# A change to a kernel

A Trainium2 kernel in Tile. Each change is traced through the code before it is run; then its result is given, and at the end why.

## The inputs

The reference program's inputs, by name, type and shape:

~~~text
x: float32 [8, 96, 64, 64]
L0_conv_in_proj_w: float32 [384, 96]
L0_conv_conv_w: float32 [192, 1, 4]
L0_conv_conv_b: float32 [192]
L0_conv_x_proj_w: float32 [38, 192]
L0_conv_dt_proj_w: float32 [192, 6]
L0_conv_dt_proj_b: float32 [192]
L0_conv_A_log: float32 [192, 16]
L0_conv_D: float32 [192]
L0_conv_out_proj_w: float32 [96, 192]
L0_conv_ln_gamma: float32 [96]
L0_conv_ln_beta: float32 [96]
L1_attn_Wqkv: float32 [96, 288]
L1_attn_bqkv: float32 [288]
L1_attn_Wff: float32 [96, 96]
L1_attn_bff: float32 [96]
L1_ffn_W1: float32 [384, 96]
L1_ffn_b1: float32 [384]
L1_ffn_W2: float32 [96, 384]
L1_ffn_b2: float32 [96]
~~~

## The kernel

This version passes the check below. Parts that the changes do not touch are left out, as marked.

~~~python
from contextlib import ExitStack
import concourse.bass as bass
import concourse.tile as tile
from concourse import mybir
from concourse.masks import make_identity
from concourse._compat import with_exitstack
F32 = mybir.dt.float32
F32R = mybir.dt.float32r
F16 = mybir.dt.float16
F8 = mybir.dt.float8e5
AF = mybir.ActivationFunctionType
ALU = mybir.AluOpType
C = 96
NS = 16
NJ = 3
NG = 4
NU = NJ * NG * 2
T = 512
# ... lines 19 to 50 stand in the diff
    ctx: ExitStack,
    tc: tile.TileContext,
    x: bass.AP,
    in_proj_w: bass.AP,
    conv_w: bass.AP,
    conv_b: bass.AP,
    x_proj_w: bass.AP,
    dt_proj_w: bass.AP,
    dt_proj_b: bass.AP,
    A_log: bass.AP,
    D: bass.AP,
    out_proj_w: bass.AP,
    ln_gamma: bass.AP,
    ln_beta: bass.AP,
    Wqkv: bass.AP,
    bqkv: bass.AP,
    Wff: bass.AP,
    bff: bass.AP,
    W1: bass.AP,
    b1: bass.AP,
    W2: bass.AP,
    b2: bass.AP,
    out: bass.AP,
):
    nc = tc.nc
    B, _, L = x.shape
    NP = B // 2
    NCH = L // T
    PSUM = bass.MemoryType.PSUM
    const = ctx.enter_context(tc.tile_pool(name="const", bufs=1))
    p1 = ctx.enter_context(tc.tile_pool(name="p1", bufs=1))
    p2 = ctx.enter_context(tc.tile_pool(name="p2", bufs=2))
# ... lines 83 to 93 stand in the diff
        nc.gpsimd.affine_select(
            out=t, in_=t, pattern=[[-size, n], [0, size]], compare_op=ALU.is_ge,
            fill=0.0, base=0, channel_multiplier=1,
        )
        nc.gpsimd.affine_select(
            out=t, in_=t, pattern=[[size, n], [0, size]], compare_op=ALU.is_ge,
            fill=0.0, base=size - 1, channel_multiplier=-1,
        )
        return t.rearrange("p n s -> p (n s)")
    groups = blocks("groups", 3, 32, 1.0)
    heads = blocks("heads", 16, 6, 0.25)
    sel = const.tile([128, NG, 2, 128], F32R, name="sel")
    for g in range(NG):
        for b in range(2):
            sn = p2.tile([128, NG, 32], F32, tag="hs", name="sn", bufs=3)
            for q in range(2):
                rows = slice(64 + 32 * q, 96 + 32 * q)
                nc.vector.memset(sn[rows], 1.0)
                nc.gpsimd.affine_select(
                    out=sn[rows], in_=sn[rows], pattern=[[-1, NG], [0, 32]],
                    compare_op=ALU.is_equal, fill=0.0, base=-(16 * b + 4 * g),
                    channel_multiplier=1,
                )
            nc.vector.tensor_copy(sel[64:128, g, b], sn[64:128].rearrange("p n e -> p (n e)"))
    ssum = const.tile([128, 32], F32, name="ssum")
    for n in range(NG):
        rows = slice(32 * n, 32 * n + 32)
        nc.vector.tensor_copy(ssum[rows], ident[rows, rows])
    gamma = const.tile([128, C], F32, name="gamma")
    nc.sync.dma_start(gamma, ln_gamma.unsqueeze(0).to_broadcast([128, C]))
    idb = const.tile([C + 1, C], F32, name="idb")
    nc.vector.tensor_copy(idb[0:C], ident[0:C, 0:C])
    nc.sync.dma_start(idb[C : C + 1], ln_beta.unsqueeze(0))
    xr = const.tile([C + 1, 2, T], F32, name="xr")
    nc.vector.memset(xr[C : C + 1], 1.0)
    cb = const.tile([128, NJ], F32, name="cb")
    dtb = const.tile([128, NJ], F32, name="dtb")
    dvec = const.tile([128, NJ], F32, name="dvec")
    aneg = const.tile([128, 2 * NJ, NG], F32, name="aneg")
    b1q = const.tile([128, 3], F32, name="b1q")
    b2q = const.tile([C, 1], F32, name="b2q")
    cw = const.tile([C, 2, 4], F32, name="cw")
    with nc.allow_non_contiguous_dma(reason="small per-channel vectors"):
        for h in range(2):
            rows = slice(64 * h, 64 * h + 64)
            nc.scalar.dma_start(cb[rows], conv_b.rearrange("(j p) -> p j", p=64))
# ... lines 140 to 150 stand in the diff
    nc.scalar.activation(aneg, aneg, AF.Exp)
    nc.vector.tensor_scalar_mul(aneg, aneg, -1.0)
    wk = const.tile([C, 4, 2 * C], F32, name="wk")
    wz = const.tile([C, 2 * C], F32, name="wz")
    xpT = const.tile([128, NJ, C], F32, name="xpT")
    dtT = const.tile([2 * RANK, NJ, 128], F32, name="dtT")
    woT = const.tile([128, NJ, C], F32, name="woT")
    dd = const.tile([128, NJ, 128], F32, name="dd")
    wqkv = const.tile([C + 1, 3 * C], F32, name="wqkv")
    wqT = const.tile([C, C + 1], F32, name="wqT")
    wff = const.tile([C, C], F32, name="wff")
    bffr = const.tile([C + 1, C], F32, name="bffr")
    w1T = const.tile([C, HID], F8, name="w1T")
    w2T = const.tile([128, 3, C], F8, name="w2T")
    nc.sync.dma_start(wqkv[0:C], Wqkv)
    nc.sync.dma_start(wqkv[C : C + 1], bqkv.unsqueeze(0))
    nc.sync.dma_start(wff, Wff)
    nc.sync.dma_start(bffr[C : C + 1], bff.unsqueeze(0))
    def passing(shape, name):
        return p2.tile(shape, F32, tag="pr", name=name, bufs=4)
    wn = passing([C, 4, C], "wn")
    nc.sync.dma_start(wn, in_proj_w.rearrange("(g p) c -> p g c", p=C))
    for k in range(4):
        ps = psum()
        for g in range(2):
            ws = p2.tile([C, C], F32, tag="hs", name="ws", bufs=3)
            nc.vector.tensor_scalar_mul(ws, wn[:, g, :], cw[:, g, k : k + 1])
            nc.tensor.transpose(ps[0:C, g * C : (g + 1) * C], ws, ident[0:C, 0:C])
        nc.vector.tensor_copy(wk[:, k, :], ps[0:C, 0 : 2 * C])
    ps = psum()
    for g in range(2):
        nc.tensor.transpose(ps[0:C, g * C : (g + 1) * C], wn[:, 2 + g, :], ident[0:C, 0:C])
    nc.vector.tensor_copy(wz, ps[0:C, 0 : 2 * C])
    xn = passing([C, NJ, 128], "xn")
    nc.vector.memset(xn, 0.0)
    dn = passing([128, NJ, 2 * RANK], "dn")
    nc.vector.memset(dn, 0.0)
    xsrc = x_proj_w.rearrange("r (j e) -> r j e", e=64)
    with nc.allow_non_contiguous_dma(reason="small weights"):
        for h in range(2):
            cols = slice(64 * h, 64 * h + 64)
            for to, of, n in ((0, 0, RANK), (32, RANK, NS), (64, RANK + NS, NS)):
                nc.sync.dma_start(
                    xn[to + n * h : to + n * h + n, :, cols], xsrc[of : of + n]
                )
            nc.scalar.dma_start(
                dn[cols, :, RANK * h : RANK * h + RANK],
                dt_proj_w.rearrange("(j p) r -> p j r", p=64),
            )
    for j in range(NJ):
        ps = psum()
        nc.tensor.transpose(ps[:, 0:C], xn[:, j, :], ident[0:C, 0:C])
        nc.tensor.transpose(ps[0 : 2 * RANK, C : C + 128], dn[:, j, :], ident)
        nc.vector.tensor_copy(xpT[:, j, :], ps[:, 0:C])
        nc.vector.tensor_copy(dtT[:, j, :], ps[0 : 2 * RANK, C : C + 128])
        nc.vector.tensor_scalar_mul(dd[:, j, :], ident, dvec[:, j : j + 1])
    on = passing([C, NJ, 2, 64], "on")
    for h in range(2):
        nc.sync.dma_start(on[:, :, h, :], out_proj_w.rearrange("c (j e) -> c j e", e=64))
    ps = psum()
    for j in range(NJ):
        nc.tensor.transpose(
            ps[:, j * C : (j + 1) * C], on[:, j].rearrange("p h e -> p (h e)"),
            ident[0:C, 0:C],
        )
    nc.vector.tensor_copy(woT.rearrange("p j c -> p (j c)"), ps[:, 0 : NJ * C])
    ps = psum()
    nc.tensor.transpose(ps[0:C, 0 : C + 1], wqkv[:, 0:C], ident[0 : C + 1, 0 : C + 1])
    nc.vector.tensor_copy(wqT, ps[0:C, 0 : C + 1])
    w1n = passing([128, 3, C], "w1n")
    nc.sync.dma_start(w1n, W1.rearrange("(m p) c -> p m c", p=128))
    ps = psum()
    for m in range(3):
        nc.tensor.transpose(ps[0:C, m * 128 : (m + 1) * 128], w1n[:, m, :], ident)
    nc.vector.tensor_copy(w1T, ps[0:C, 0:HID], saturate=False)
    w2n = passing([C, HID], "w2n")
    nc.sync.dma_start(w2n, W2)
    ps = psum()
    for m in range(3):
        nc.tensor.transpose(
            ps[:, m * C : (m + 1) * C], w2n[:, m * 128 : (m + 1) * 128], ident[0:C, 0:C]
        )
    nc.vector.tensor_copy(
        w2T.rearrange("p m c -> p (m c)"), ps[:, 0 : 3 * C], saturate=False
    )
    b8 = p2.tile([128, 4], F8, tag="qT", name="b8")
    nc.vector.tensor_copy(b8[:, 0:3], b1q, saturate=False)
    nc.vector.tensor_copy(b8[0:C, 3:4], b2q, saturate=False)
    nc.vector.tensor_copy(b1q, b8[:, 0:3])
# ... lines 240 to 250 stand in the diff
        nmr = p2.tile([128, n], F32, tag=f"nm{tag}", name="nm")
        st = p2.tile([128, n, 6], F32, tag=f"st{tag}", name="st")
        for i in range(n):
            nc.vector.bn_stats(st[:, i, :], src[:, i, :])
        for i in range(n):
            nc.vector.bn_aggr(mv[:, i, :], st[:, i, :])
        nc.gpsimd.tensor_scalar_mul(nmr, mv[:, :, 0], -1.0)
        rsqrt(rstd, mv[:, :, 1], 1e-5)
        nc.gpsimd.tensor_mul(nmr, nmr, rstd)
        return rstd, nmr
    def normalise(dst, src, norm, q):
# ... lines 262 to 310 stand in the diff
        h = 3 if c else 0
        if not c:
            nc.vector.memset(t[:, :, 0:3], 0.0)
        nc.sync.dma_start(
            t[:, :, 3 - h : T + 3],
            x[2 * p : 2 * p + 2, :, c * T - h : (c + 1) * T].rearrange("b c t -> c b t"),
        )
        x_next[p, c] = t
    def chain_p(p, c, s, after):
        rstd, nmr = gn[p]
        xt = x_next.pop((p, c))
        u = p1.tile([C, 2, T + 3], F32, tag="u", name="u")
        for b in range(2):
            nc.scalar.activation(
                u[:, b, :], xt[:, b, :], AF.Identity,
                bias=nmr[:, b : b + 1], scale=rstd[:, b : b + 1],
            )
        if c == 0:
            nc.vector.memset(u[:, :, 0:3], 0.0)
# ... lines 330 to 344 stand in the diff
                nc.tensor.matmul(
                    ps[64 * b : 64 * b + 64, :], lhsT=wz[:, 64 * j : 64 * j + 64],
# ... lines 347 to 375 stand in the diff
        nc.scalar.copy(dbl, ps[0:64, :])
# ... lines 377 to 411 stand in the diff
            for n in range(NG):
                nc.sync.dma_start(
                    t[32 * n : 32 * n + 32],
                    s[of][:, j, :].rearrange("(q e) t -> e q t", e=32),
                )
    def rows_b(s, g):
        t = s["b", g] = p2.tile([128, 2, T], F32, tag="bb", name="bb", bufs=NG)
        for n in range(NG):
            nc.sync.dma_start(
                t[32 * n : 32 * n + 32],
                s["bd"].rearrange("(b n) t -> n b t", b=2)[NG * g + n]
                .unsqueeze(0)
                .to_broadcast([32, 2, T]),
            )
    def where(u):
        return u // (2 * NG), (u // 2) % NG, u % 2
    def products_b(s, u):
        j, g, b = where(u)
        dbu = s["dbu", u] = p2.tile([128, 2, T], F32, tag="dbu", name="dbu", bufs=AHEAD + 1)
        nc.gpsimd.tensor_mul(
            dbu, s["du", j][:, 2 * b : 2 * b + 2, :],
            s["b", g][:, b, :].unsqueeze(1).to_broadcast([128, 2, T]),
# ... lines 434 to 440 stand in the diff
    def decay(s, u, h):
        j, g, b = where(u)
        da = s["da", u, h] = ps_all.tile([128, T], F32, tag="da", name="da", bufs=2)
        nc.scalar.activation(
            da, s["dl", j][:, 2 * b + h, :], AF.Exp, scale=aneg[:, 2 * j + h, g : g + 1]
        )
# ... lines 447 to 457 stand in the diff
                q = 64 * b + 32 * h
                nc.tensor.matmul(
# ... lines 460 to 467 stand in the diff
            return (s, v) if v < NU else (nxt, v - NU)
        if u:
            nc.scalar.copy(state["new"][:, u - 1, :], s.pop(("hs", u - 1))[:, :, T - 1])
        else:
            if prev is not None:
# ... lines 473 to 489 stand in the diff
            products_b(to, v)
        hs = s["hs", u] = p2.tile([128, 2, T], F32, tag="hs", name="hs", bufs=3)
        dbu = s.pop(("dbu", u))
        to, v = at(u + 1)
        for h in range(2):
            nc.vector.tensor_tensor_scan(
                hs[:, h, :], s.pop(("da", u, h)), dbu[:, h, :],
                0.0 if first else state["last"][:, u, h : h + 1], ALU.mult, ALU.add,
            )
# ... lines 499 to 524 stand in the diff
                nc.tensor.matmul(
                    ps[:, k * C : (k + 1) * C], lhsT=xr[:, b, k * 128 : (k + 1) * 128], rhs=idb,
# ... lines 527 to 559 stand in the diff
        norm = norm_stats(x1, 2 * NK, "x")
# ... lines 561 to 571 stand in the diff
                t = t1e[:, b * NK + k, :]
                nc.tensor.matmul(
                    ps[0 : C + 1, 0 : C + 1], lhsT=t, rhs=t, start=(k == 0), stop=(k == NK - 1)
                )
            return ps[0 : C + 1, 0 : C + 1]
        def collect(b, ps):
            if c == 0:
                nc.vector.tensor_copy(gram[p][:, b, :], ps)
            else:
# ... lines 581 to 589 stand in the diff
        kept[p, c] = (x1d, t1d)
# ... lines 591 to 630 stand in the diff
        x2 = p2.tile([128, NK, C], F32, tag=of_x2 or f"x2{b}", name="x2", bufs=bufs)
        tp = p2.tile([128, NK, C + 1], F32, tag=of_t1 or f"tp{b}", name="tp", bufs=bufs)
        nc.sync.dma_start(tp, t1d[:, blk, :])
        nc.sync.dma_start(x2, x1d[:, blk, :])
        yield
        ps = psum(bank)
        for k in range(NK):
            nc.tensor.transpose(ps[0 : C + 1, k * 128 : (k + 1) * 128], tp[:, k, :], ident)
        yield
        tT = p2.tile([C + 1, T], F32, tag="rows", name="tT")
        nc.scalar.copy(tT, ps[0 : C + 1, :])
        yield
        ps = psum(bank)
        for k in range(NK):
            nc.tensor.matmul(
                ps[:, k * C : (k + 1) * C], lhsT=tT[:, k * 128 : (k + 1) * 128],
                rhs=attn_w[p][:, b, :], start=True, stop=True,
            )
        yield
        x2f = x2.rearrange("p k c -> p (k c)")
# ... lines 651 to 656 stand in the diff
        yield
        ps = psum(bank)
        for k in range(NK):
            nc.tensor.transpose(ps[0:C, k * 128 : (k + 1) * 128], o2[:, k, :], ident)
        yield
        qT = p2.tile([C, T], F8, tag="qT", name="qT")
        nc.scalar.activation(qT, ps[0:C, :], AF.Copy, saturate=False)
        yield
        h8 = []
        h16 = []
        def hidden(m):
            ps = psum(bank)
            nc.tensor.matmul(
                ps, lhsT=w1T[:, m * 128 : (m + 1) * 128], rhs=qT, start=True, stop=True
            )
            return ps
        def rounded(m, ps):
            h16.append(p2.tile([128, T], F16, tag="h16", name="h16"))
            nc.scalar.copy(h16[m], ps)
# ... lines 676 to 684 stand in the diff
        rounded(0, ps)
        ps = hidden(1)
        yield
        rounded(1, ps)
        relu(0)
        ps = hidden(2)
        yield
        rounded(2, ps)
        relu(1)
        yield
        relu(2)
        yield
        ps = psum(bank)
        for m in range(3):
            nc.tensor.matmul(
                ps[0:C, :], lhsT=w2T[:, m, :], rhs=h8[0][:, m, :], start=(m == 0), stop=(m == 2)
            )
# ... lines 702 to 708 stand in the diff
        yield
        res = p2.tile([C, T], F32, tag="rows", name="res")
        nc.vector.tensor_add(res, ps[0:C, :], y16)
        nc.sync.dma_start(out[2 * p + b, :, c * T : (c + 1) * T], res)
    chunks = [(p, c) for p in range(NP) for c in range(NCH)]
    slots = [{} for _ in chunks]
# ... lines 715 to 721 stand in the diff
    for g in range(NG):
# ... lines 723 to 753 stand in the diff
            running[name] = gen
        if next(running[name], "end") == "end":
            del running[name]
    def run_out(gens, lag=0):
        waiting, gens, turn = list(gens), [], 0
        while waiting or gens:
            while waiting and turn >= 0:
                gens.append(waiting.pop(0))
                turn -= lag
            gens = [g for g in gens if next(g, "end") != "end"]
            turn += 1
    with tc.manual_schedule():
        for u in range(AHEAD):
            products_b(slots[0], u)
        for h in range(2):
            decay(slots[0], 0, h)
        rows_c(slots[0], 0)
        for i, (p, c) in enumerate(chunks):
            s = slots[i]
            prev = slots[i - 1] if i else None
            nxt = slots[i + 1] if i + 1 < N else None
            def steps(u):
                if u == 0:
                    spread(s, 1)
                if u == 2 * NG:
                    spread(s, 2)
# ... lines 780 to 804 stand in the diff
    "L0_conv_conv_w",
    "L0_conv_conv_b",
    "L0_conv_x_proj_w",
    "L0_conv_dt_proj_w",
    "L0_conv_dt_proj_b",
    "L0_conv_A_log",
    "L0_conv_D",
    "L0_conv_out_proj_w",
    "L0_conv_ln_gamma",
    "L0_conv_ln_beta",
    "L1_attn_Wqkv",
    "L1_attn_bqkv",
    "L1_attn_Wff",
    "L1_attn_bff",
    "L1_ffn_W1",
    "L1_ffn_b1",
    "L1_ffn_W2",
    "L1_ffn_b2",
]
def kernel(**inputs):
    import numpy as _np
    import concourse.bacc as _bacc
    import concourse.tile as _tile
    from concourse import mybir as _mybir
    from concourse.bass_utils import run_bass_kernel_spmd as _run
    nc = _bacc.Bacc("TRN2", target_bir_lowering=False, num_devices=1)
    shape = inputs["x"].shape
    flat = (shape[0], shape[1], shape[2] * shape[3])
    arrays, args = {}, []
    for name in _INS:
# ... lines 835 to 838 left out
        args.append(
            nc.dram_tensor(
                f"in_{name}_dram", a.shape, _mybir.dt.from_np(a.dtype), kind="ExternalInput"
            ).ap()
        )
    args.append(nc.dram_tensor("out_0_dram", flat, _mybir.dt.float32, kind="ExternalOutput").ap())
# ... lines 845 to 847 left out
    return r.results[0]["out_0_dram"].reshape(shape)
~~~

## The check

Each version is built for the chip and then run in the instruction-level simulator with its race detector on. The run must end, and the outputs must be finite and agree with the reference within bounds. A version can fail by a data race, a semaphore race, a deadlock, NaN or inf, wrong values, a read of memory that it has not written, or a refusal by the build. The simulator fills memory that was never written with NaN and refuses most reads of bytes that still belong to an earlier tile. Tile gives a tile its slot at its first write; tiles of one tag take their slots in the order in which the code first writes them, while other ready work may be reordered; a deadlock over slots is found when the kernel is built.

## Change 1, to the kernel above

~~~diff
--- before.py
+++ after.py
@@ -19,32 +19,33 @@
 NK = T // 128
 HID = 384
 RANK = 6
+ROWS_B = (16, 18, 20, 22)
 AHEAD = 3
 STEPS = {
-    0: "F0 F1 W1 W1",
-    1: "P W1 F0 F1",
-    2: "P F1 F0 E W1 Ga",
-    3: "W1 F0 E P F1",
-    4: "F0 E P F1 Ga Gb",
-    5: "F0 P F1",
-    6: "F0 P F1 W1 Gc",
-    7: "W1 W1 F0 P Gc",
-    8: "W1 F0 E P Gc",
-    9: "F0 P Gc",
-    10: "F0 P W1 Gc",
-    11: "E P W1 W1",
-    12: "E P W1 Gc",
-    13: "E P F1",
-    14: "Ga",
-    15: "E P F1",
-    16: "P F1",
-    17: "P E F1 F0",
-    18: "F1 E",
-    19: "E F0",
-    20: "E F0 F1",
-    21: "F0 F1",
-    22: "F0 F1 W0",
-    23: "F1 W0 W0",
+    0: "F0 F1",
+    1: "P F0 F1",
+    2: "F0 F1 E G0",
+    3: "F1 E P G6",
+    4: "E F1 P",
+    5: "F0 E P",
+    6: "F0 E P",
+    7: "E F0 P",
+    8: "E W0 F0 P",
+    9: "F0 F1 E W0 P G0 G1 G2 G3 G4 G5",
+    10: "P F0 W0",
+    11: "F0 E P W0 G6",
+    12: "W0 E P F0",
+    13: "F0 P W1 G6",
+    14: "E F1 F0 P W1 G6",
+    15: "F1 E F0 P W1 G5 G6",
+    16: "E F1 W1 G6",
+    17: "W1 G6 F1 P",
+    18: "F1 P",
+    19: "E F1 P",
+    20: "E F1 F0",
+    21: "E F1 P",
+    22: "E F1",
+    23: "E F0 F1 P",
 }
 @with_exitstack
 def tile_mamba_linear_attention_ffn(
@@ -83,11 +84,65 @@
     dram = ctx.enter_context(tc.tile_pool(name="dram", bufs=2, space=bass.MemoryType.DRAM))
     ps_all = ctx.enter_context(tc.tile_pool(name="ps_all", bufs=1, space=PSUM))
     def psum(tag="mp"):
-        return ps_all.tile([128, T], F32, tag=tag, name=tag, bufs=2 if tag == "mp" else 1)
+        return ps_all.tile([128, T], F32, tag=tag, name=tag, bufs=2 if tag == "cc" else 1)
     ident = const.tile([128, 128], F32, name="ident")
     make_identity(nc, ident)
     mhalf = const.tile([128, 8], F32, name="mhalf")
     nc.vector.memset(mhalf, -0.5)
+    def rsqrt(out_, var, eps):
+        nc.gpsimd.tensor_scalar_add(out_, var, eps)
+        nc.gpsimd.tensor_tensor(
+            out_, out_, mhalf[0 : out_.shape[0], 0 : out_.shape[1]], op=ALU.pow
+        )
+    gn = {}
+    def chain_g(p, ahead=1):
+        st = p2.tile([C, 2, NCH, 6], F32, tag="gnst", name="gnst")
+        def load(c):
+            if ahead > 1:
+                t = p2.tile([128, 2, T], F32, tag="dbu", name="xg", bufs=AHEAD + 1)[0:C]
+            else:
+                t = p1.tile([C, 2, T], F32, tag="xg", name="xg")
+            nc.sync.dma_start(
+                t, x[2 * p : 2 * p + 2, :, c * T : (c + 1) * T].rearrange("b c t -> c b t")
+            )
+            return t
+        loaded = [load(c) for c in range(ahead)]
+        yield
+        for c in range(NCH):
+            t = loaded.pop(0)
+            for b in range(2):
+                nc.vector.bn_stats(st[:, b, c, :], t[:, b, :])
+            if c + ahead < NCH:
+                loaded.append(load(c + ahead))
+            yield
+        mv = p2.tile([C, 2, 2], F32, tag="gnmv", name="gnmv")
+        for b in range(2):
+            nc.vector.bn_aggr(mv[:, b, :], st[:, b].rearrange("p c s -> p (c s)"))
+        mean = p2.tile([C, 2], F32, tag="gnmean", name="gnmean")
+        rstd = p2.tile([C, 2], F32, tag="gnrstd", name="gnrstd")
+        dev = p2.tile([C, 2], F32, tag="gndev", name="gndev")
+        m0 = p2.tile([C, 2], F32, tag="gnm0", name="gnm0")
+        nmr = p2.tile([C, 2], F32, tag="gnnmr", name="gnnmr")
+        nc.vector.tensor_copy(m0, mv[:, :, 0])
+        yield
+        ps = psum("mE")
+        nc.tensor.matmul(ps[0:C, 0:2], lhsT=groups, rhs=m0, start=True, stop=True)
+        yield
+        nc.vector.tensor_scalar_mul(mean, ps[0:C, 0:2], 1.0 / 3.0)
+        nc.vector.tensor_sub(dev, m0, mean)
+        nc.vector.tensor_mul(dev, dev, dev)
+        nc.vector.tensor_add(dev, dev, mv[:, :, 1])
+        yield
+        ps = psum("mE")
+        nc.tensor.matmul(ps[0:C, 0:2], lhsT=groups, rhs=dev, start=True, stop=True)
+        yield
+        nc.vector.tensor_scalar_mul(dev, ps[0:C, 0:2], 1.0 / 3.0)
+        rsqrt(rstd, dev, 1e-5)
+        yield
+        nc.vector.scalar_tensor_tensor(nmr, mean, -1.0, rstd, ALU.mult, ALU.mult)
+        gn[p] = (rstd, nmr)
+    first_g = chain_g(0, AHEAD + 1)
+    next(first_g)
     def blocks(name, size, n, value):
         t = const.tile([C, n, size], F32, name=name)
         nc.vector.memset(t, value)
@@ -140,11 +195,10 @@
             nc.scalar.dma_start(dtb[rows], dt_proj_b.rearrange("(j p) -> p j", p=64))
             nc.scalar.dma_start(dvec[rows], D.rearrange("(j p) -> p j", p=64))
         for n in range(NG):
-            for i in range(2 * NJ):
-                nc.scalar.dma_start(
-                    aneg[32 * n : 32 * n + 32, i, :],
-                    A_log[32 * i : 32 * i + 32].rearrange("e (g n) -> e g n", n=NG)[:, :, n],
-                )
+            nc.scalar.dma_start(
+                aneg[32 * n : 32 * n + 32],
+                A_log.rearrange("(i e) (g n) -> e i g n", e=32, n=NG)[:, :, :, n],
+            )
         nc.scalar.dma_start(b1q, b1.rearrange("(m p) -> p m", p=128))
         nc.scalar.dma_start(b2q, b2.unsqueeze(1))
         nc.scalar.dma_start(cw, conv_w.rearrange("(g p) o k -> p g (o k)", p=C))
@@ -240,11 +294,6 @@
     nc.vector.tensor_copy(b2q, b8[0:C, 3:4])
     t1e = const.tile([128, 2 * NK, C + 1], F32, name="t1e")
     nc.vector.memset(t1e[:, :, C : C + 1], 1.0)
-    def rsqrt(out_, var, eps):
-        nc.gpsimd.tensor_scalar_add(out_, var, eps)
-        nc.gpsimd.tensor_tensor(
-            out_, out_, mhalf[0 : out_.shape[0], 0 : out_.shape[1]], op=ALU.pow
-        )
     def norm_stats(src, n, tag):
         mv = p2.tile([128, n, 2], F32, tag=f"mv{tag}", name="mv")
         rstd = p2.tile([128, n], F32, tag=f"rs{tag}", name="rs")
@@ -262,49 +311,6 @@
         nc.scalar.activation(
             dst, src, AF.Identity, bias=norm[1][:, q : q + 1], scale=norm[0][:, q : q + 1]
         )
-    gn = {}
-    def chain_g(p):
-        st = p2.tile([C, 2, NCH, 6], F32, tag="gnst", name="gnst")
-        def load(c):
-            t = p1.tile([C, 2, T], F32, tag="xg", name="xg")
-            nc.sync.dma_start(
-                t, x[2 * p : 2 * p + 2, :, c * T : (c + 1) * T].rearrange("b c t -> c b t")
-            )
-            return t
-        t = load(0)
-        yield
-        for c in range(NCH):
-            for b in range(2):
-                nc.vector.bn_stats(st[:, b, c, :], t[:, b, :])
-            if c + 1 < NCH:
-                t = load(c + 1)
-            yield
-        mv = p2.tile([C, 2, 2], F32, tag="gnmv", name="gnmv")
-        for b in range(2):
-            nc.vector.bn_aggr(mv[:, b, :], st[:, b].rearrange("p c s -> p (c s)"))
-        mean = p2.tile([C, 2], F32, tag="gnmean", name="gnmean")
-        rstd = p2.tile([C, 2], F32, tag="gnrstd", name="gnrstd")
-        dev = p2.tile([C, 2], F32, tag="gndev", name="gndev")
-        m0 = p2.tile([C, 2], F32, tag="gnm0", name="gnm0")
-        nmr = p2.tile([C, 2], F32, tag="gnnmr", name="gnnmr")
-        nc.vector.tensor_copy(m0, mv[:, :, 0])
-        yield
-        ps = psum("mE")
-        nc.tensor.matmul(ps[0:C, 0:2], lhsT=groups, rhs=m0, start=True, stop=True)
-        yield
-        nc.vector.tensor_scalar_mul(mean, ps[0:C, 0:2], 1.0 / 3.0)
-        nc.vector.tensor_sub(dev, m0, mean)
-        nc.vector.tensor_mul(dev, dev, dev)
-        nc.vector.tensor_add(dev, dev, mv[:, :, 1])
-        yield
-        ps = psum("mE")
-        nc.tensor.matmul(ps[0:C, 0:2], lhsT=groups, rhs=dev, start=True, stop=True)
-        yield
-        nc.vector.tensor_scalar_mul(dev, ps[0:C, 0:2], 1.0 / 3.0)
-        rsqrt(rstd, dev, 1e-5)
-        yield
-        nc.vector.scalar_tensor_tensor(nmr, mean, -1.0, rstd, ALU.mult, ALU.mult)
-        gn[p] = (rstd, nmr)
     x_next = {}
     def load_x(p, c):
         t = p1.tile([C, 2, T + 3], F32, tag="x", name="x")
@@ -330,15 +336,13 @@
         if after:
             load_x(*after)
         yield
-        def conv(j):
-            ps = psum()
-            for k in range(4):
+        def conv(j, ps, part):
+            for k in range(2 * part, 2 * part + 2):
                 for b in range(2):
                     nc.tensor.matmul(
                         ps[64 * b : 64 * b + 64, :], lhsT=wk[:, k, 64 * j : 64 * j + 64],
                         rhs=u[:, b, k : k + T], start=(k == 0), stop=(k == 3),
                     )
-            return ps
         def proj_z(j):
             ps = psum()
             for b in range(2):
@@ -347,29 +351,32 @@
                     rhs=u[:, b, 3 : T + 3], start=True, stop=True,
                 )
             return ps
-        ps = conv(0)
-        yield
-        xz = s["xz"] = p2.tile([128, 2 * NJ, T], F32, tag="xz", name="xz")
+        xm = zs = None
         for j in range(NJ):
-            nxt = conv(j + 1) if j + 1 < NJ else proj_z(0)
-            nc.scalar.activation(xz[:, j, :], ps, AF.Identity, bias=cb[:, j : j + 1])
-            ps = nxt
-            if j + 1 == NJ:
-                ps2 = proj_z(1)
+            if j:
+                nc.scalar.activation(xm[:, j - 1, :], ps, AF.Identity, bias=cb[:, j - 1 : j])
+            ps = psum()
+            conv(j, ps, 0)
             yield
-        nc.scalar.copy(xz[:, 3, :], ps)
-        nc.scalar.copy(xz[:, 4, :], ps2)
-        ps = proj_z(2)
-        yield
-        nc.scalar.copy(xz[:, 5, :], ps)
-        yield
-        nc.scalar.activation(xz, xz, AF.Silu)
+            conv(j, ps, 1)
+            yield
+            if not j:
+                xm = s["xm"] = p2.tile([128, NJ, T], F32, tag="xm", name="xm")
+        nc.scalar.activation(xm[:, NJ - 1, :], ps, AF.Identity, bias=cb[:, NJ - 1 : NJ])
+        zs = s["zs"] = p2.tile([128, NJ, T], F32, tag="zs", name="zs")
+        for j in range(NJ):
+            ps = proj_z(j)
+            yield
+            nc.scalar.copy(zs[:, j, :], ps)
+        yield
+        nc.scalar.activation(xm, xm, AF.Silu)
+        nc.scalar.activation(zs, zs, AF.Silu)
         yield
         dbl = p1.tile([64, T], F32, tag="dbl", name="dbl")
         ps = psum()
         for j in range(NJ):
             nc.tensor.matmul(
-                ps[0:C, :], lhsT=xpT[:, j, :], rhs=xz[:, j, :],
+                ps[0:C, :], lhsT=xpT[:, j, :], rhs=xm[:, j, :],
                 start=(j == 0), stop=(j == NJ - 1),
             )
         yield
@@ -377,35 +384,28 @@
         cs = s["cs"] = p2.tile([128, T], F32R, tag="cs", name="cs")
         nc.scalar.copy(cs[64:96], ps[64:96, :])
         nc.vector.tensor_sub(cs[96:128], ps[64:96, :], cs[64:96].bitcast(F32))
-        yield
         bd = s["bd"] = dram.tile([2 * NS, T], F32, tag="bd", name="bd")
         nc.sync.dma_start(bd, dbl[32:64, :])
-        pd = []
-        for j in range(2):
+        delta = p1.tile([128, NJ, T], F32, tag="delta", name="delta")
+        for j in range(NJ):
             ps = psum()
             nc.tensor.matmul(
                 ps, lhsT=dtT[:, j, :], rhs=dbl[0 : 2 * RANK, :], start=True, stop=True
             )
-            pd.append(ps)
-        yield
-        delta = p1.tile([128, NJ, T], F32, tag="delta", name="delta")
-        for j in range(2):
-            nc.scalar.activation(delta[:, j, :], pd[j], AF.Identity, bias=dtb[:, j : j + 1])
-        ps = psum()
-        nc.tensor.matmul(ps, lhsT=dtT[:, 2, :], rhs=dbl[0 : 2 * RANK, :], start=True, stop=True)
-        yield
-        nc.scalar.activation(delta[:, 2, :], ps, AF.Identity, bias=dtb[:, 2:3])
-        yield
+            yield
+            nc.scalar.activation(delta[:, j, :], ps, AF.Identity, bias=dtb[:, j : j + 1])
         nc.scalar.activation(delta, delta, AF.Softplus)
         yield
         ld = s["ld"] = dram.tile([128, NJ, T], F32, tag="ld", name="ld")
-        nc.sync.dma_start(ld, delta)
+        lu = s["lu"] = dram.tile([128, NJ, T], F32, tag="lu", name="lu")
         du = p1.tile([128, NJ, T], F32, tag="du", name="du")
-        for j in range(NJ):
-            nc.gpsimd.tensor_mul(du[:, j, :], delta[:, j, :], xz[:, j, :])
-        yield
-        lu = s["lu"] = dram.tile([128, NJ, T], F32, tag="lu", name="lu")
-        nc.sync.dma_start(lu, du)
+        for part in (slice(0, 1), slice(1, NJ)):
+            for j in range(NJ)[part]:
+                nc.gpsimd.tensor_mul(du[:, j, :], delta[:, j, :], xm[:, j, :])
+            nc.sync.dma_start(ld[:, part, :], delta[:, part, :])
+            nc.sync.dma_start(lu[:, part, :], du[:, part, :])
+            if not part.start:
+                yield
     def spread(s, j):
         for to, of in (("du", "lu"), ("dl", "ld")):
             t = s[to, j] = p2.tile([128, 4, T], F32, tag=to, name=to)
@@ -434,7 +434,7 @@
         )
     def rows_c(s, u):
         j, g, b = where(u)
-        cc = s["cc"] = ps_all.tile([128, T], F32, tag="cc", name="cc", bufs=1)
+        cc = s["cc", u] = ps_all.tile([128, T], F32, tag="cc", name="cc", bufs=2)
         nc.tensor.matmul(
             cc, lhsT=sel[64:128, g, b], rhs=s["cs"][64:128, :], start=True, stop=True
         )
@@ -447,11 +447,6 @@
     state = {}
     def sums(s, u):
         j, g, _ = where(u)
-        if g == 0:
-            s["y"] = ps_all.tile([128, T], F32, tag="y", name="y", bufs=1)
-            nc.tensor.matmul(
-                s["y"], lhsT=dd[:, j, :], rhs=s["xz"][:, j, :], start=True, stop=False
-            )
         for b in range(2):
             pr = s.pop(("pr", u - 1 + b))
             for h in range(2):
@@ -460,8 +455,13 @@
                     s["y"][q : q + 32, :], lhsT=ssum, rhs=pr[:, h, :],
                     start=False, stop=(g == NG - 1),
                 )
+    def skip(s, j):
+        s["y"] = ps_all.tile([128, T], F32, tag="y", name="y", bufs=1)
+        nc.tensor.matmul(
+            s["y"], lhsT=dd[:, j, :], rhs=s["xm"][:, j, :], start=True, stop=False
+        )
     def gate(s, j):
-        zs = s["xz"][:, NJ + j, :]
+        zs = s["zs"][:, j, :]
         nc.vector.tensor_mul(zs, s["y"], zs)
     def unit(s, prev, nxt, first, u, steps):
         def at(v):
@@ -473,17 +473,18 @@
                 nc.scalar.copy(state["new"][:, NU - 1, :], prev.pop(("hs", NU - 1))[:, :, T - 1])
             state["last"] = state.get("new")
             state["new"] = p2.tile([128, NU, 2], F32, tag="state", name="state")
-        if u % 2 == 0:
-            if u % (2 * NG) == 0:
-                if u or prev is not None:
-                    sums(s if u else prev, (u or NU) - 1)
-            else:
-                sums(s, u - 1)
+        to, v = at(u + 1)
+        if to is not None:
+            rows_c(to, v)
+        if u % 2 == 0 and (u or prev is not None):
+            sums(s if u else prev, (u or NU) - 1)
         if u % (2 * NG) == 1:
             if u > 1:
                 gate(s, u // (2 * NG) - 1)
             elif prev is not None:
                 gate(prev, NJ - 1)
+            skip(s, u // (2 * NG))
+        steps(u)
         steps(u)
         to, v = at(u + AHEAD)
         if to is not None:
@@ -499,26 +500,24 @@
             if to is not None:
                 decay(to, v, h)
         pr = s["pr", u] = p2.tile([128, 2, T], F32, tag="pr", name="pr", bufs=4)
-        nc.vector.tensor_mul(pr, hs, s["cc"].unsqueeze(1).to_broadcast([128, 2, T]))
-        if to is not None:
-            rows_c(to, v)
+        nc.vector.tensor_mul(
+            pr, hs, s.pop(("cc", u)).unsqueeze(1).to_broadcast([128, 2, T])
+        )
     gram = {}
     kept = {}
     def chain_e(p, c, s):
-        zs = s["xz"][:, NJ : 2 * NJ, :]
+        zs = s["zs"]
         o = t1e[:, :, 0:C]
         def half(t, b):
             return t[:, b * NK : (b + 1) * NK, :]
-        def project(b):
+        def project(b, ps, part):
             rows = slice(64 * b, 64 * b + 64)
-            ps = psum("mE")
-            for k in range(NK):
+            for k in range(2 * part, 2 * part + 2):
                 for j in range(NJ):
                     nc.tensor.matmul(
                         ps[:, k * C : (k + 1) * C], lhsT=zs[rows, j, k * 128 : (k + 1) * 128],
                         rhs=woT[rows, j, :], start=(j == 0), stop=(j == NJ - 1),
                     )
-            return ps[:, 0 : NK * C].rearrange("p (k c) -> p k c", c=C)
         def tokens(b):
             ps = psum("mE")
             for k in range(NK):
@@ -527,33 +526,38 @@
                     start=True, stop=True,
                 )
             return ps[:, 0 : NK * C].rearrange("p (k c) -> p k c", c=C)
-        def scaled(b):
+        def scale(dst, src, norm, part):
+            for i in range(2 * part, 2 * part + 2):
+                normalise(dst[:, i, :], src[:, i, :], norm, i)
+        def gains(b):
             nc.gpsimd.tensor_mul(
                 half(o, b), half(o, b), gamma.unsqueeze(1).to_broadcast([128, NK, C])
             )
-        ps = project(0)
         nc.sync.dma_start(
             xr[0:C], x[2 * p : 2 * p + 2, :, c * T : (c + 1) * T].rearrange("b c t -> c b t")
         )
-        yield
-        nc.scalar.copy(half(o, 0), ps)
-        ps = project(1)
-        yield
-        nc.scalar.copy(half(o, 1), ps)
-        yield
+        for b in range(2):
+            ps = psum("mE")
+            for part in range(2):
+                project(b, ps, part)
+                yield
+            nc.scalar.copy(half(o, b), ps[:, 0 : NK * C].rearrange("p (k c) -> p k c", c=C))
+            yield
         norm = norm_stats(o, 2 * NK, "o")
         yield
-        for i in range(NK):
-            normalise(o[:, i, :], o[:, i, :], norm, i)
-        yield
-        scaled(0)
+        scale(o, o, norm, 0)
+        yield
+        scale(o, o, norm, 1)
+        yield
+        gains(0)
         ps = tokens(0)
-        yield
-        for i in range(NK, 2 * NK):
-            normalise(o[:, i, :], o[:, i, :], norm, i)
-        scaled(1)
+        scale(o, o, norm, 2)
+        yield
+        scale(o, o, norm, 3)
         x1 = p1.tile([128, 2 * NK, C], F32, tag="x1", name="x1")
         nc.vector.tensor_add(half(x1, 0), ps, half(o, 0))
+        yield
+        gains(1)
         ps = tokens(1)
         yield
         nc.vector.tensor_add(half(x1, 1), ps, half(o, 1))
@@ -561,11 +565,9 @@
         yield
         x1d = dram.tile([128, 2 * NK, C], F32, tag="x1d", name="x1d", bufs=NCH + 4)
         nc.sync.dma_start(x1d, x1)
-        for i in range(NK):
-            normalise(t1e[:, i, 0:C], x1[:, i, :], norm, i)
-        yield
-        for i in range(NK, 2 * NK):
-            normalise(t1e[:, i, 0:C], x1[:, i, :], norm, i)
+        scale(o, x1, norm, 0)
+        scale(o, x1, norm, 1)
+        yield
         def products(b):
             ps = psum("mE")
             for k in range(NK):
@@ -581,9 +583,12 @@
                 nc.vector.tensor_add(gram[p][:, b, :], ps, gram[p][:, b, :])
         if c == 0:
             gram[p] = p2.tile([C + 1, 2, C + 1], F32, tag="gram", name="gram")
+        scale(o, x1, norm, 2)
         ps = products(0)
         yield
         collect(0, ps)
+        scale(o, x1, norm, 3)
+        yield
         ps = products(1)
         t1d = dram.tile([128, 2 * NK, C + 1], F32, tag="t1d", name="t1d", bufs=NCH + 4)
         nc.sync.dma_start(t1d, t1e)
@@ -591,40 +596,37 @@
         yield
         collect(1, ps)
     attn_w = {}
-    def chain_w(p):
-        w = attn_w[p] = p2.tile([C + 1, 2, C], F32, tag="attw", name="attw")
-        for b in range(2):
-            ps = psum("mF")
-            nc.tensor.matmul(
-                ps[0 : C + 1, 0:C], lhsT=gram[p][:, b, :], rhs=wqkv[:, C : 2 * C],
-                start=True, stop=True,
-            )
-            yield
-            gk = p1.tile([C + 1, C], F32, tag="gk", name="gk")
-            nc.vector.tensor_copy(gk, ps[0 : C + 1, 0:C])
-            yield
-            ps = psum("mF")
-            nc.tensor.matmul(
-                ps[0:C, 0:C], lhsT=wqkv[:, 2 * C : 3 * C], rhs=gk, start=True, stop=True
-            )
-            yield
-            kv = p1.tile([C, C], F32, tag="kv", name="kv")
-            nc.vector.tensor_mul(kv, ps[0:C, 0:C], heads)
-            yield
-            ps = psum("mF")
-            nc.tensor.matmul(ps[0:C, 0:C], lhsT=kv, rhs=wff, start=True, stop=True)
-            yield
-            kf = p1.tile([C, C], F32, tag="kf", name="kf")
-            nc.vector.tensor_copy(kf, ps[0:C, 0:C])
-            yield
-            ps = psum("mF")
-            nc.tensor.matmul(ps[0 : C + 1, 0:C], lhsT=wqT, rhs=kf, start=True, stop=True)
-            yield
-            nc.vector.tensor_copy(w[0:C, b, :], ps[0:C, 0:C])
-            nc.vector.tensor_add(w[C : C + 1, b, :], ps[C : C + 1, 0:C], bffr[C : C + 1, :])
-            if b == 0:
-                yield
-    def chain_f(p, c, b, bank, of_t1=None, of_x2=None):
+    def chain_w(p, b, bank):
+        if p not in attn_w:
+            attn_w[p] = p2.tile([C + 1, 2, C], F32, tag="attw", name="attw")
+        w = attn_w[p]
+        ps = psum(bank)
+        nc.tensor.matmul(
+            ps[0 : C + 1, 0:C], lhsT=gram[p][:, b, :], rhs=wqkv[:, C : 2 * C],
+            start=True, stop=True,
+        )
+        yield
+        gk = p2.tile([C + 1, C], F32, tag="gk", name="gk")
+        nc.vector.tensor_copy(gk, ps[0 : C + 1, 0:C])
+        ps = psum(bank)
+        nc.tensor.matmul(
+            ps[0:C, 0:C], lhsT=wqkv[:, 2 * C : 3 * C], rhs=gk, start=True, stop=True
+        )
+        yield
+        kv = p2.tile([C, C], F32, tag="kv", name="kv")
+        nc.vector.tensor_mul(kv, ps[0:C, 0:C], heads)
+        ps = psum(bank)
+        nc.tensor.matmul(ps[0:C, 0:C], lhsT=kv, rhs=wff, start=True, stop=True)
+        yield
+        kf = p2.tile([C, C], F32, tag="kf", name="kf")
+        nc.vector.tensor_copy(kf, ps[0:C, 0:C])
+        ps = psum(bank)
+        nc.tensor.matmul(ps[0 : C + 1, 0:C], lhsT=wqT, rhs=kf, start=True, stop=True)
+        yield
+        nc.vector.tensor_copy(w[0:C, b, :], ps[0:C, 0:C])
+        nc.vector.tensor_add(w[C : C + 1, b, :], ps[C : C + 1, 0:C], bffr[C : C + 1, :])
+    def chain_f(p, c, b, banks, of_t1=None, of_x2=None):
+        bank = banks[0]
         x1d, t1d = kept[p, c]
         blk = slice(b * NK, (b + 1) * NK)
         bufs = 4 if of_t1 else 1
@@ -651,6 +653,7 @@
         nc.vector.tensor_add(x2f, ps[:, 0 : NK * C], x2f)
         norm = norm_stats(x2, NK, f"f{b}")
         yield
+        bank = banks[1]
         o2 = p1.tile([128, NK, C], F32, tag="o2", name="o2")
         for k in range(NK):
             normalise(o2[:, k, :], x2[:, k, :], norm, k)
@@ -676,9 +679,12 @@
         def relu(m):
             if not m:
                 h8.append(p1.tile([128, 3, T], F8, tag="h8", name="h8"))
-            nc.gpsimd.tensor_scalar(
-                h16[m], h16[m], b1q[:, m : m + 1], 0.0, ALU.add, ALU.max
-            )
+            if of_t1:
+                nc.vector.tensor_scalar(
+                    h16[m], h16[m], b1q[:, m : m + 1], 0.0, ALU.add, ALU.max
+                )
+            else:
+                nc.scalar.activation(h16[m], h16[m], AF.Relu, bias=b1q[:, m : m + 1])
             nc.gpsimd.tensor_copy(h8[0][:, m, :], h16[m], saturate=False)
         ps = hidden(0)
         yield
@@ -702,7 +708,10 @@
         yield
         y16 = p1.tile([C, T], F16, tag="y16", name="y16")
         nc.scalar.copy(y16, ps[0:C, :])
-        nc.gpsimd.tensor_scalar(y16, y16, b2q, None, ALU.add)
+        if of_t1:
+            nc.vector.tensor_scalar(y16, y16, b2q, None, ALU.add)
+        else:
+            nc.scalar.activation(y16, y16, AF.Identity, bias=b2q)
         ps = psum(bank)
         for k in range(NK):
             nc.tensor.transpose(ps[0:C, k * 128 : (k + 1) * 128], x2[:, k, :], ident)
@@ -715,7 +724,7 @@
     N = len(chunks)
     LAG = NCH + 1
     load_x(0, 0)
-    for _ in chain_g(0):
+    for _ in first_g:
         pass
     for _ in chain_p(0, 0, slots[0], chunks[1]):
         pass
@@ -723,31 +732,31 @@
         rows_b(slots[0], g)
     spread(slots[0], 0)
     running = {}
+    running["P"] = chain_p(*chunks[1], slots[1], chunks[2])
+    for _ in range(5):
+        next(running["P"])
     def step(name, i, u):
         p, c = chunks[i]
+        if name[0] == "W" and c != 1 or name[0] == "G" and c != int(name[1]):
+            return
         if name[0] == "G":
-            when = {"a": c == 0, "b": 0 < c < NCH - 1, "c": c == NCH - 2}[name[1]]
-            if not when or p + 1 == NP:
-                return
             name = "G"
-        if name[0] == "W":
-            if p == 0 or c != int(name[1]):
-                return
-            name = "W"
         if name not in running:
             gen = None
-            if name == "P" and u == 1 and i + 1 < N:
-                after = chunks[i + 2] if i + 2 < N else None
-                gen = chain_p(*chunks[i + 1], slots[i + 1], after)
+            if name == "P" and u == 17 and i + 2 < N:
+                after = chunks[i + 3] if i + 3 < N else None
+                gen = chain_p(*chunks[i + 2], slots[i + 2], after)
             elif name == "E" and u == 2 and i:
                 gen = chain_e(*chunks[i - 1], slots[i - 1])
-            elif name == "F0" and u == 17 and i >= LAG:
-                gen = chain_f(*chunks[i - LAG], 0, "mF")
-            elif name == "F1" and u == 13 and i >= LAG:
-                gen = chain_f(*chunks[i - LAG], 1, "mE")
-            elif name == "W":
-                gen = chain_w(p - 1)
-            elif name == "G":
+            elif name == "F0" and u == 20 and i >= LAG:
+                gen = chain_f(*chunks[i - LAG], 1, ("mE", "mF"))
+            elif name == "F1" and u == 9 and i >= LAG:
+                gen = chain_f(*chunks[i - LAG], 0, ("mE", "mF"))
+            elif name == "W0" and u == 8 and p:
+                gen = chain_w(p - 1, 0, "mE")
+            elif name == "W1" and u == 13 and p:
+                gen = chain_w(p - 1, 1, "mp")
+            elif name == "G" and c == 0 and u == 2 and p + 1 < NP:
                 gen = chain_g(p + 1)
             if gen is None:
                 return
@@ -780,25 +789,27 @@
                 for name in STEPS[u].split():
                     step(name, i, u)
                 if nxt is not None:
-                    if u == 18:
-                        rows_b(nxt, 0)
+                    if u == 16:
                         spread(nxt, 0)
-                        rows_b(nxt, 1)
-                    if u in (20, 22):
-                        rows_b(nxt, u // 2 - 8)
+                    if u in ROWS_B:
+                        rows_b(nxt, ROWS_B.index(u))
             for u in range(NU):
                 unit(s, prev, nxt, c == 0, u, steps)
     s = slots[N - 1]
     sums(s, NU - 1)
     gate(s, NJ - 1)
-    run_out([running[name] for name in ("F0", "F1")])
     rest = [(p, c, b) for p in range(NP) for c in range(NCH) for b in range(2)]
     rest = rest[2 * (N - LAG) :]
     banks = ("mE", "mF", "cc", "y")
-    run_out([chain_e(*chunks[N - 1], s)])
-    run_out([chain_f(*r, banks[i % 4], "dbu", "pr") for i, r in enumerate(rest) if r[0] < NP - 1], 4)
-    run_out([chain_w(NP - 1)])
-    run_out([chain_f(*r, banks[i % 4], "dbu", "pr") for i, r in enumerate(rest) if r[0] == NP - 1], 4)
+    def tail_f(p):
+        return [
+            chain_f(*r, (banks[i % 4],) * 2, "dbu", "pr")
+            for i, r in enumerate(r for r in rest if r[0] == p)
+        ]
+    run_out([*running.values(), chain_e(*chunks[N - 1], s)])
+    run_out(tail_f(NP - 2), 4)
+    run_out([chain_w(NP - 1, b, banks[b]) for b in range(2)])
+    run_out(tail_f(NP - 1), 4)
 _INS = [
     "x",
     "L0_conv_in_proj_w",
~~~

### Trace

1. Hunks in order.
 - `STEPS` is rewritten and `ROWS_B` added.
 - `psum` gives two buffers to "cc" and one to all other tags, "mp" included.
 - `rsqrt` and `chain_g` move up. `chain_g(0, AHEAD + 1)` loads through p2 tag "dbu".
 - `aneg` is loaded by one DMA per `n`.
 - `chain_p`: conv is split in two parts; `xz` becomes `xm` and `zs`, both in p2; deltas go one at a time; the `ld`/`lu` writes are split.
 - `rows_c` uses the key `("cc", u)` and two buffers.
 - `skip` takes the y start out of `sums`.
 - `unit` calls `rows_c` early, then `skip`, then `steps(u)`, with a second `steps(u)` line standing next to it.
 - `chain_e` has finer yields. `chain_w` runs per b with a bank argument. `chain_f` takes two banks and moves its relu and bias work to ACT or DVE.
 - `step` gets new start conditions; P now prepares chunk i+2. The `rows_b` timing and the tail change.

2. PSUM count: mp 1, cc 2, mE 1, mF 1, da 2, y 1. That is 8 banks of 2 KiB, exactly the eight per partition given in the Trainium skill's page "PSUM — Partial Sum Buffer". The setup code takes one `psum()` at a time and copies it out before the next, so one "mp" is enough there.

3. `first_g`: does it use names not yet defined? `next(first_g)` runs only the loads. `groups` is read after later `next` calls, which come after `groups = blocks(...)`. The "dbu" tiles are read by `bn_stats` on rows 0:C, and only those rows are written. `for _ in first_g` finishes before `products_b(slots[0], u)`, so the four slots are free again. Closed.

4. `skip` and `sums`: at u=1 `gate(prev, NJ - 1)` reads the old y, then `skip(s, 0)` opens a new one with `start=True` over all 128 partitions. `sums` at u=2 accumulates with `start=False`. At u=8 `sums` closes j=0; u=9 gates and starts j=1. The order holds.

5. `steps(u)`: is the second call real? The new side of the hunk prints `+        steps(u)` followed by the context line `steps(u)`, and the header count of 18 new lines needs both. Every unit therefore walks its STEPS entry twice, and repeats `spread` and `rows_b`.

6. What was the table built for? Calls of `chain_p`: 1 (u); 2 to 7 (two parts for each of three convs); 8 to 10 (`proj_z`); then the last copy, the Silu, the dbl matmul, three deltas, the Softplus and two du parts. That gives 18 yields and a final return, 19 calls. "P" stands in STEPS at u=17, 18, 19, 21, 23, then 1, 3 to 15: 5 + 14 = 19. The table fits one call per unit, and the preamble's `for _ in range(5)` matches the five late slots.

7. Repeated `spread(s, 1)` at u=0: "du" has two slots. du0 is live and the first copy of du1 is never read, so its release follows its own DMAs. The second copy can take that slot, since Tile allocates from free slots. The repeated `rows_b` behaves the same way. Wasteful, but no fault follows from the printed lines.

8. Chunk 0 with double calls. The preamble has run five calls of P for chunk 1. Then u=1 makes calls 6, 7; u=3: 8, 9; u=4: 10, 11; u=5: 12, 13; u=6: 14, 15; u=7: 16, 17; u=8: 18 and the end. Further P tokens return until u=17, where P for chunk 2 starts (`u == 17 and i + 2 < N`). u=17 makes calls 1, 2; u=18: 3, 4; u=19: 5, 6; u=21: 7, 8; u=23: 9, 10.

9. Call 4 (u=18) first writes `xm` of chunk 2, the third tile in two slots. Chunk 0's `xm` is last read by `skip(s, 2)` at u=17, emitted before `steps`. Closed.

10. Call 8 makes chunk 2's `zs` tile; call 9, at u=23 of chunk 0, first writes it with `nc.scalar.copy(zs[:, j, :], ps)`. Tag "zs" is in p2 with bufs=2, and chunks 0 and 1 hold both slots. Is either free? Chunk 0's `zs` is still to be written by `gate(prev, NJ - 1)` at u=1 of chunk 1, then read by `project` in `chain_e` from u=2. Chunk 1's is needed even later. Neither is free. With one call per unit this write would fall at call 9, u=5 of chunk 1 by the table. E has by then issued b=0's projections and issues part 0 of b=1 in the same unit; part 1 follows at u=6. Where exactly that single-call version would stand need not be settled here.

11. Does waiting at u=23 close a cycle? The copy is on ACT. Behind it on ACT, still in unit 23, comes `decay(to, v, h)` for unit 0 of chunk 1, which writes `da`. DVE's `tensor_tensor_scan` of unit 0 needs that `da`, and on DVE `gate(prev, NJ - 1)` is written after that scan, at u=1. The release of chunk 0's `zs` needs this gate and then E's matmuls. So the copy waits for the release, the release for gate and `project`, gate for the scan, the scan for decay, and decay for ACT to pass the copy. "PSUM — Partial Sum Buffer" in the Trainium skill gives ScalarE and VectorE strict FIFO queues, and the code sits in `tc.manual_schedule()`, so the written order stands. The cycle closes.

12. Could another order dodge it? Even with other ready ACT work let past the copy, there are further collisions. At chunk 9, u=9, second pass, F1 call 2 takes the single "mE" bank, and its reader `nc.scalar.copy(tT, ...)` comes only at u=14. W0's next matmul into "mE", written right after in the same pass, must wait for it. PE then holds up `rows_c` of u=10 and later, DVE stops at the product of unit 11, and ACT stops at the state copy of u=13, ahead of the tT copy. A second cycle.

13. Remaining places: `gn[1]` is read by P at chunk 6, u=17, and G ends at chunk 5, so it exists. `kept` and `attn_w` entries precede their readers. The `aneg` DMA fills 32 partitions per n with matching (e, i, g) shapes. ReLU and bias on ACT use SBUF operands and `[P, 1]` biases, which are legal.

14. Ranking: the `zs` slot cycle at the end of chunk 0 comes first and follows from the written order; the "mE" cycle at chunk 9 comes later. No uninitialised read or unordered access is met before them. The forecast is a deadlock over slots, most likely found at build.

Verdict before the run: it deadlocks (chance of passing: 4 in 100).

### Result

The version deadlocked.

~~~text
DeadlockException: Deadlock detected!
Tile zs_1037 (needed by I-1083, InstTensorCopy from kernel.py::370) is waiting for a slot of tag 'zs' (without tag= or offset=, a tile's tag is its name) of pool 'p2' (bufs=2); all of that tag's slots are held by zs_377, zs_582.
Tile mp_1084 (needed by I-1085, InstMatmult from kernel.py::349) is waiting for a slot of tag 'mp' (without tag= or offset=, a tile's tag is its name) of pool 'ps_all' (bufs=1); all of that tag's slots are held by mp_1038.
Tile dbu_1150 (needed by I-1151, InstTensorTensor from kernel.py::431) is waiting for a slot of tag 'dbu' (without tag= or offset=, a tile's tag is its name) of pool 'p2' (bufs=4); all of that tag's slots are held by dbu_1041, dbu_1069, dbu_1091, dbu_1130.
If the tiles on a line above must be live at the same time, raise bufs= for their tag or give some of them another tag.
  line 856, in kernel: with _tile.TileContext(nc) as tc:
~~~

## Trying a fix

Steps 5, 8, 10 and 11 found it: the doubled `steps(u)` brings call 9's copy I-1083 to u=23; zs_377 and zs_582 fill tag 'zs'. Step 10's open case also needs closing: at u=5, call 9 and its "mp" matmul precede `project(1, ps, 1)`. Repair: one walk, call 9 after that projection.

~~~diff
--- before.py
+++ after.py
@@ -28,6 +28,6 @@
     3: "F1 E P G6",
     4: "E F1 P",
-    5: "F0 E P",
-    6: "F0 E P",
+    5: "F0 E",
+    6: "F0 E P P",
     7: "E F0 P",
     8: "E W0 F0 P",
@@ -485,5 +485,4 @@
                 gate(prev, NJ - 1)
             skip(s, u // (2 * NG))
-        steps(u)
         steps(u)
         to, v = at(u + AHEAD)
~~~

One walk restores 19 calls of P, 18 of E and 16 of each F. Moving one P from u=5 to u=6 puts call 9 behind E's last read of the old `zs`; call 10 stays at u=6, so "mp" is still free for W1 at u=13. No buffer is added. G shares "mE" with E and F1 at c=6, but each reader is reachable. The tail's "mE" sharing and the unprinted SBUF total remain the risks. Chance of passing: 82 in 100.

The patched version was refused by the build.

~~~text
ValueError: Unable to balance aps with more than 3 dims for APs aneg_157 and in_L0_conv_A_log_dram with shapes [32, 24, 1, 1] and [32, 6, 4, 1]; aps [[24, 32], [1, 24], [1, 1], [1, 1]] and [[16, 32], [512, 6], [4, 4], [1, 1]]
  Generated at kernel.py:198
  line 855, in kernel: with _tile.TileContext(nc) as tc:
~~~

### A second try, on top of the first

The deadlock is gone; the build now gets to a refusal that it hid. At kernel.py:198 the change's single `aneg` DMA per `n` fails to balance. The message gives `aneg_157` the access pattern [24, 32], [1, 24], [1, 1], [1, 1], and `A_log` [16, 32], [512, 6], [4, 4], [1, 1]. For a fixed `n`, the walk over `g` steps 4 elements and the walk over `i` steps 32 rows of 16, which is 512. They do not merge, and since the last step is 4, a unit dim is appended. That makes four dims where three are allowed. Step 13 checked only the shapes. A possible repair takes one loop out of the DMA. A loop over `g` leaves [16, 32], [512, 6], [1, 1] and needs four DMAs per `n`, against six before the change. The new split `ld` and `lu` DMAs keep three dims.

~~~diff
--- before.py
+++ after.py
@@ -196,8 +196,9 @@
             nc.scalar.dma_start(dvec[rows], D.rearrange("(j p) -> p j", p=64))
         for n in range(NG):
-            nc.scalar.dma_start(
-                aneg[32 * n : 32 * n + 32],
-                A_log.rearrange("(i e) (g n) -> e i g n", e=32, n=NG)[:, :, :, n],
-            )
+            for g in range(NG):
+                nc.scalar.dma_start(
+                    aneg[32 * n : 32 * n + 32, :, g],
+                    A_log.rearrange("(i e) (g n) -> e i g n", e=32, n=NG)[:, :, g, n],
+                )
         nc.scalar.dma_start(b1q, b1.rearrange("(m p) -> p m", p=128))
         nc.scalar.dma_start(b2q, b2.unsqueeze(1))
~~~

Each DMA now covers 32 partitions by six values, [24, 32], [4, 6], [1, 1] on the tile side, so both sides have three dims with equal counts. The sixteen writes are disjoint and fill all 24 columns of every partition before the Exp reads `aneg`. The block already allows non-contiguous DMAs, and `cb` is loaded in the same form. What remains is a further fault shown only once the build completes: a race or wrong values in the reordered chains. Chance of passing: 85 in 100.

The patched version passed the check.

The run confirms that the three hunks together pass the check; the patched version was not run on a chip. No run tested the move of P from u=5 to u=6 alone. The patch cures both faults: it takes back only part of the `aneg` merge, four DMAs per `n` instead of one, and puts calls 9 and 10 of P in one unit. With one walk per unit, a third "zs" slot is another way to close the case at u=5, if SBUF has room. It was not run, and with two walks the "mE" cycle of step 12 would remain.

## Why change 1 failed

The rule, from the message and the code: a first write waits for a slot, and here its release lies behind that write in written order. In the original kernel `xz` was first written at u=3 with E ahead of P in that entry, after E's last projection.

The second rule, from the refusal: a DMA's two sides must balance in at most three dims, a unit dim included. The original loop over `i` kept within that.

On a chip. The build stops while the instructions are being ordered, so no program exists and nothing reaches a chip.

The trace in hindsight. Steps 5, 8, 10 and 11 decided the first fault. Step 12 names the wrong stops in "DVE stops at the product of unit 11" and "ACT stops at the state copy of u=13", though its cycle closes all the same: W0's fifth call, at u=10, puts `nc.vector.tensor_copy(w[0:C, b, :], ps[0:C, 0:C])` on DVE, which reads the matmul that waits for "mE", so DVE stops there, ahead of scan 10. Unit 10's `decay(to, v, h)` then waits for a `da` slot that scan 10 must free, so ACT stops in unit 10, still ahead of the tT copy. "chunk 9" in steps 12 and 14 and "chunk 6" and "chunk 5" in step 13 rest on NCH being 8, which follows from `NCH = L // T` with L = 64 * 64 and T = 512. The second cycle of step 12 was not run; the patched version lacks it, since W0 ends at u=12 and F1 takes "mE" at u=14.

Step 13 passed the `aneg` DMA because its shapes match, which they do, but did not count its dims; the build refused it. The first result leaves the repeated `spread` of step 7 open, and the patched version no longer repeats it.

To carry over. When a change prepares work further ahead or resumes its generators more often per unit, list for each tag the unit of the new tile's first write against the last read or write of each tile that then holds one of the tag's slots. Unless a slot is free, for at least one of these tiles that last read or write must be written first, or it must not depend on the new write, whether through data, through slots or through the order of an engine's queue. When a change merges DMAs, count the dims of both sides after merging, with the unit dim that a strided last dim, such as the one of step 4 here, brings.
